# A change to a kernel

A Trainium2 kernel in raw Bass. Each change is traced through the code before it is run; then its result is given, and at the end why.

## The inputs

From the reference program:

~~~python
kernel_name = 'mk_decoder_preln_d2_seqx_r4_5f9f77'
~~~

The reference program's inputs, by name, type and shape:

~~~text
x: float32 [8, 112, 512]
ctx_2048: float32 [8, 375, 512]
mask_BxS2_ik0: int32 [8, 375]
mask_BxS2_bk0: bool [8, 375]
L0_attn_wq: float32 [512, 512]
L0_attn_bq: float32 [512]
L0_attn_wk: float32 [512, 512]
L0_attn_bk: float32 [512]
L0_attn_wv: float32 [512, 512]
L0_attn_bv: float32 [512]
L0_attn_wo: float32 [512, 512]
L0_attn_bo: float32 [512]
L0_xattn_Wq: float32 [512, 512]
L0_xattn_bq: float32 [512]
L0_xattn_Wk: float32 [512, 512]
L0_xattn_bk: float32 [512]
L0_xattn_Wv: float32 [512, 512]
L0_xattn_bv: float32 [512]
L0_xattn_Wo: float32 [512, 512]
L0_xattn_bo: float32 [512]
L0_xattn_ln_gamma: float32 [512]
L0_xattn_ln_beta: float32 [512]
L0_xattn_residual_scale: float32 []
L0_ffn_ln1_w: float32 [512]
L0_ffn_ln2_w: float32 [512]
L0_ffn_Wq: float32 [512, 4096]
L0_ffn_Wk: float32 [512, 512]
L0_ffn_Wv: float32 [512, 512]
L0_ffn_Wo: float32 [4096, 512]
L0_ffn_Wr: float32 [512, 32]
L0_ffn_expert_bias: float32 [32]
L0_ffn_Wg: float32 [32, 512, 256]
L0_ffn_Wu: float32 [32, 512, 256]
L0_ffn_Wd: float32 [32, 256, 512]
L0_ffn_Wsg: float32 [512, 256]
L0_ffn_Wsu: float32 [512, 256]
L0_ffn_Wsd: float32 [256, 512]
L1_attn_Wq: float32 [512, 512]
L1_attn_Wk: float32 [512, 512]
L1_attn_Wv: float32 [512, 512]
L1_attn_Wo: float32 [512, 512]
L1_attn_learnable_bias: float32 [32, 256]
L1_attn_softmax_offset: float32 [32]
L1_xattn_norm_w: float32 [512]
L1_xattn_wq: float32 [512, 512]
L1_xattn_wk: float32 [512, 512]
L1_xattn_wv: float32 [512, 512]
L1_xattn_wo: float32 [512, 512]
L1_xattn_wg: float32 [512, 512]
L1_ffn_w_gate: float32 [2048, 512]
L1_ffn_w_up: float32 [2048, 512]
L1_ffn_w_down: float32 [512, 2048]
~~~

## The kernel

This version passes the check below. Parts that the changes do not touch are left out, as marked.

~~~python
from collections import namedtuple
from contextlib import ExitStack, contextmanager
import numpy as np
import concourse.bass as bass
from concourse import mybir
F32 = mybir.dt.float32
F32R = mybir.dt.float32r
BF16 = mybir.dt.bfloat16
I32 = mybir.dt.int32
U8 = mybir.dt.uint8
ALU = mybir.AluOpType
ACT = mybir.ActivationFunctionType
AX_X = mybir.AxisListType.X
P = 128
B, S, D = 8, 112, 512
KC = D // P
T = B * S
NH = 2
HB = B // NH
HT = T // NH
# ... lines 21 to 26 left out
E_MOE, TOPK, EI = 32, 8, 256
NC = EI // P
NP_ = 3
# ... lines 30 to 35 stand in the diff
FFN = 2048
NG = 4
GQ = 8
PW = EW // NP_
CONSTS = {}
_at = 0
for _name, _w in (("ident", P), ("halves", 2), ("causal", S),
                  ("cos16", S), ("sin16", S), ("cos128", S), ("sin128", S), ("power", B)):
    CONSTS[_name] = (_at, _w)
    _at += _w
# ... lines 46 to 52 stand in the diff
ROWS = {}
_at = 0
for _name, _w in (("a_bv", D), ("a_bo", D), ("x_bv", D), ("x_bo", D), ("gamma", D), ("beta", D),
# ... lines 56 to 62 left out
def semaphores(nc, name):
    taken = []
    def sem(n):
        taken.append(nc.alloc_semaphore(f"{name}_{n}"))
        return taken[-1]
    yield sem
    nc.clear_and_free_semaphores(taken)
    nc.all_engine_barrier()
# ... lines 71 to 88 left out
def normalise(nc, g, name, src, kind, eps2=0.0, w=None, keep=None, early=None,
              first=False, ahead=()):
    with ExitStack() as ctx:
        def sb(n, shape):
            return ctx.enter_context(nc.sbuf_tensor(f"{name}_{n}", shape, F32))
        sem = ctx.enter_context(semaphores(nc, name))
# ... lines 95 to 97 left out
        stats = g.stats
# ... lines 99 to 104 left out
        stats_done, aggr_done, var_done, rstd_done, h_done = map(sem, ("stats", "aggr", "var", "rstd", "h"))
# ... lines 106 to 108 left out
        if early:
            early_in, early_hi, early_lo = map(sem, ("early_in", "early_hi", "early_lo"))
        block = ctx.enter_context(nc.Block())
        if early:
            @block.sync
            def _(sp):
                early.load(sp, early_in)
                for dst, src, arrived in ahead:
                    sp.dma_start(dst, src).then_inc(arrived, 16)
# ... lines 118 to 156 left out
        def _(pool):
            if kind != "rms":
                pool.wait_ge(var_done, 1)
                pool.tensor_tensor(rstd[:, :], var[:, :], g.const("power")[0:S, :], ALU.pow).then_inc(rstd_done, 1)
            if kind != "ln":
                pool.wait_ge(ms_done, 1)
                pool.tensor_tensor(rrms[:, :], ms[:, :], g.const("power")[0:S, :], ALU.pow).then_inc(rrms_done, 1)
            if early:
                early.split_low(pool, early_hi, early_lo)
# ... lines 166 to 181 left out
        def _(pe):
            for b in range(B):
                pe.wait_ge(ready, b + 1)
                if b >= 4:
                    pe.wait_ge(lo_done, b - 3)
                for k in range(KC):
                    t = pe.transpose(g.bank[b % 4][:, k * S:(k + 1) * S], y[:, b, k * P:(k + 1) * P],
                                     g.const("ident")[0:S, 0:S])
                t.then_inc(tr_done, 1)
# ... lines 191 to 194 left out
def project(nc, g, name, w_dram, M, out, weights, bias=None, scale=None, rope=None, value=None, also=None,
            early=None, meanwhile=None):
    with ExitStack() as ctx:
        def sb(n, shape, dt=F32):
            return ctx.enter_context(nc.sbuf_tensor(f"{name}_{n}", shape, dt))
        sem = ctx.enter_context(semaphores(nc, name))
# ... lines 201 to 205 left out
        if early:
            early_in, early_hi, early_lo = map(sem, ("early_in", "early_hi", "early_lo"))
# ... lines 208 to 221 left out
        block = ctx.enter_context(nc.Block())
# ... lines 223 to 391 left out
def self_attention(nc, g, name, x, qT, kT, v, heads, scale, bias, wo_dram, tables_dram, wo_bias=None, sink=None, bias_in=None,
                   halves=None):
    SG = heads // 16
# ... lines 395 to 397 left out
    with ExitStack() as ctx:
        def sb(n, shape, dt=F32):
            return ctx.enter_context(nc.sbuf_tensor(f"{name}_{n}", shape, dt))
        sem = ctx.enter_context(semaphores(nc, name))
# ... lines 402 to 420 left out
        block = ctx.enter_context(nc.Block())
# ... lines 422 to 428 left out
        def _(sp):
            sp.dma_start(wo[:, :, :], wo_dram).then_inc(wo_in, 16)
            sp.dma_start(tables[:, :], tables_dram).then_inc(tables_in, 16)
# ... lines 432 to 450 left out
        def _(act):
            def take_q(b):
                if b >= 2:
                    act.wait_ge(s_done, SG * (b - 1))
                for i in range(2):
                    act.activation(q_half[:, b % 2, i], qT[:, :, b * S:(b + 1) * S], ACT.Copy,
                                   scale=halves[:, i:i + 1]).then_inc(q_done, 1)
# ... lines 458 to 605 left out
def cross_attention(nc, g, name, x, qT, ctx_dram, context, w_hi, w_lo, wo_dram, kind, k_bias=None, v_bias=None,
# ... lines 607 to 610 left out
    with ExitStack() as ctx:
        def sb(n, shape, dt=F32):
            return ctx.enter_context(nc.sbuf_tensor(f"{name}_{n}", shape, dt))
        sem = ctx.enter_context(semaphores(nc, name))
# ... lines 615 to 628 left out
            stats = sb("stats", [S, 6])
# ... lines 630 to 641 left out
            one_row = sb("one_row", [P, S], BF16)
# ... lines 643 to 645 left out
        block = ctx.enter_context(nc.Block())
# ... lines 647 to 649 left out
        def _(sp):
            sp.dma_start(wo[:, :, :], wo_dram).then_inc(wo_in, 16)
            for b in range(1, B):
                if b > 1:
                    sp.wait_ge(c_lo_done, b - 1)
                sp.dma_start(c_raw[:, :, :], ctx_dram[b]).then_inc(c_in, 16)
# ... lines 656 to 760 left out
            def rows_of(b):
                dve.wait_ge(y_done, b + 1)
                if clip:
                    dve.scalar_tensor_tensor(y_rows[:, :], ps_y[0:S, :], norm.rs, norm.bo_rs,
                                             ALU.mult, ALU.add).then_inc(rows_done, 1)
                else:
                    dve.tensor_tensor(y_rows[:, :], ps_y[0:S, :], gate[:, b, :], ALU.mult).then_inc(rows_done, 1)
# ... lines 768 to 995 left out
def group_attention(nc, g, name, x2, q, kT, v, weights, wq_dram, wo_dram, rope, causal):
# ... lines 997 to 1001 left out
    scale = float(P) ** -0.5
    with ExitStack() as ctx:
        def sb(n, shape, dt=F32):
            return ctx.enter_context(nc.sbuf_tensor(f"{name}_{n}", shape, dt))
        sem = ctx.enter_context(semaphores(nc, name))
# ... lines 1007 to 1026 left out
        block = ctx.enter_context(nc.Block())
# ... lines 1028 to 1033 left out
        def unit_of(i):
            return i // UG, i // GQ % NH, i % GQ
# ... lines 1036 to 1319 left out
def moe(nc, g, name, x, x2, w, wr_dram, bias, consts_dram, w_dram, rows_dram, sums_dram):
    with ExitStack() as ctx:
        def sb(n, shape, dt=F32):
            return ctx.enter_context(nc.sbuf_tensor(f"{name}_{n}", shape, dt))
        sem = ctx.enter_context(semaphores(nc, name))
        mc = sb("consts", [P, NMCONST])
        y = sb("y", [S, B, D])
# ... lines 1327 to 1333 stand in the diff
        scT = sb("scT", [E_MOE, T])
        score = sb("score", [S, B, E_MOE])
        biased = sb("biased", [S, B, E_MOE])
        largest = sb("largest", [S, B, TOPK])
# ... lines 1338 to 1342 left out
        before = sb("before", [S, S], BF16)
        steps = sb("steps", [E_MOE, 2 * E_MOE], BF16)
        ones = sb("ones16", [S, S], BF16)
        over = sb("over", [E_MOE, T // P])
        nb = sb("nb", [E_MOE, 1])
        nb16 = sb("nb16", [E_MOE, P], BF16)
        first = sb("first", [S, E_MOE])
        key = sb("key", [S, B, E_MOE])
        place = sb("place", [S, B, TOPK])
        blk = sb("blk", [S, B, TOPK])
        row = sb("row", [S, B, TOPK])
# ... lines 1354 to 1360 stand in the diff
        idx = sb("idx", [P, NBC], I32)
        rows = sb("slot_rows", [P, 3, HR])
        zero = rows[:, 2, :]
        bT = sb("bT", [P, 2, KC, P])
        silu = sb("silu", [P, 2, EI])
        prod = sb("prod", [P, 2, EI])
        aT = sb("aT", [P, 2, NC, P])
        yb = sb("yb", [P, 2, D])
        ps_n, ps_r = g.bank[0:4], g.bank[4:6]
        ps_gu, ps_a, ps_d, ps_t = g.bank[0:2], g.bank[2], g.bank[3:5], g.bank[5:7]
        ps_c, ps_l = g.bank[5], g.bank[7]
        ps_pos = ps_c[0:S, 0:B * E_MOE].rearrange("p (b e) -> p b e", b=B)
        ps_cnt = ps_c[0:E_MOE, 256:258]
# ... lines 1374 to 1399 stand in the diff
            sp.dma_start(mc[:, :], consts_dram).then_inc(consts_in, 16)
# ... lines 1401 to 1432 stand in the diff
                                        ).then_inc(rows_in[n % 3], 16)
            def scatter(n):
                pool.wait_ge(yb_done, n + 1)
                if n >= 2:
                    pool.wait_ge(summed[n % 2], 16 * (n // 2))
                pool.indirect_dma_start(sums_dram[n % 2][:, :], bass.IndirectOffsetOnAxis(ap=idx[:, n:n + 1], axis=0),
                                        yb[:, n % 2, :], None, compute_op=ALU.add).then_inc(summed[n % 2], 16)
            pool.memset(zero, 0.0).then_inc(zero_set, 1)
# ... lines 1441 to 1443 left out
            for b in range(B):
                pool.tensor_tensor(x[:, b, :], x[:, b, :], x2[:, b, :], ALU.add).then_inc(x_done, 1)
            pool.wait_ge(idx_done, 2)
# ... lines 1447 to 1471 stand in the diff
                if u >= 2:
                    act.wait_ge(dn_done, u - 1)
                act.activation(aT[:, u % 2, :, 0:S], ps_a[:, u % 2 * EI:(u % 2 + 1) * EI]
                               .rearrange("p (c s) -> p c s", c=NC)[:, :, 0:S], ACT.Copy).then_inc(aT_done, 1)
# ... lines 1476 to 1482 stand in the diff
                act.wait_ge(tr_done, b + 1)
                act.activation(hT[:, :, b * S:(b + 1) * S],
                               ps_n[b % 4][:, 0:KC * S].rearrange("p (k s) -> p k s", k=KC), ACT.Copy).then_inc(hT_done, 1)
            for t in range(NH):
                act.wait_ge(sc_done, t + 1)
                act.activation(scT[:, t * HT:(t + 1) * HT], ps_r[t][0:E_MOE, 0:HT], ACT.Copy).then_inc(scT_done, 1)
# ... lines 1489 to 1525 stand in the diff
                                  ALU.add).then_inc(step, 1)
                dve.wait_ge(step, 1)
                for b in range(B):
                    dve.max(largest[:, b, :], biased[:, b, :]).then_inc(step, 1)
                for b in range(B):
                    dve.wait_ge(step, 2 + b)
                    dve.match_replace(replaced[:, b, :], largest[:, b, :], biased[:, b, :], NEG).then_inc(step, 1)
                dve.wait_ge(step, 1 + 2 * B)
# ... lines 1534 to 1541 left out
                dve.tensor_tensor(score[:, :, :], part[:, :, :], r_total[:, :].unsqueeze(2).broadcast_to([S, B, E_MOE]),
                                  ALU.mult).then_inc(step, 1)
            def count_blocks():
                dve.wait_ge(pos_done, 1)
                dve.tensor_copy(nb[:, :], ps_cnt[:, 0:1]).then_inc(nb_step, 1)
                dve.wait_ge(nb_step, 1)
                dve.tensor_scalar(over[:, :], mconst("blocks")[0:E_MOE], nb[:, 0:1], None, ALU.is_lt).then_inc(nb_step, 1)
                dve.wait_ge(nb_step, 2)
# ... lines 1550 to 1566 stand in the diff
                for b in range(B):
                    dve.max(place[:, b, :], key[:, b, :]).then_inc(key_step, 1)
                dve.wait_ge(key_step, 3 + B)
                dve.tensor_scalar(place[:, :, :], place[:, :, :], 1.0, None, ALU.subtract).then_inc(key_step, 1)
                dve.wait_ge(key_step, 4 + B)
                dve.tensor_scalar(blk[:, :, :], place[:, :, :], 1.0 / P, 0.498, ALU.mult, ALU.subtract).then_inc(key_step, 1)
                dve.wait_ge(key_step, 5 + B)
                dve.tensor_scalar(blk[:, :, :], blk[:, :, :], 12582912.0, 12582912.0, ALU.add, ALU.subtract
                                  ).then_inc(key_step, 1)
# ... lines 1576 to 1582 stand in the diff
                dve.wait_ge(list_done, B)
                dve.tensor_scalar(spare[:, :], ps_l[:, 0:NBC], 0.0, mconst("spare"), ALU.is_equal, ALU.mult
                                  ).then_inc(idx_done, 1)
                dve.wait_ge(idx_done, 1)
                dve.scalar_tensor_tensor(idx[:, :], ps_l[:, 0:NBC], -1.0, spare[:, :], ALU.add, ALU.add
                                         ).then_inc(idx_done, 1)
            for b in range(B):
                dve.bn_aggr(mv[:, b, :], g.stats[:, b, :]).then_inc(aggr_done, 1)
# ... lines 1591 to 1594 left out
            dve.memset(ones[:, :], 1.0).then_inc(c16_done, 1)
            dve.wait_ge(rrms_done, 1)
            for b in range(B):
                dve.scalar_tensor_tensor(y[:, b, :], x2[:, b, :], rrms[:, b:b + 1], w, ALU.mult, ALU.mult
                                         ).then_inc(y_done, 1)
# ... lines 1600 to 1605 stand in the diff
            prod_shared(1)
            add_shared(0)
            places()
# ... lines 1609 to 1635 stand in the diff
                dve.scalar_tensor_tensor(prod[:, u % 2, :], ps_gu[u % 2][:, EI:2 * EI],
# ... lines 1637 to 1648 stand in the diff
                                ).then_inc(aT_done, 1)
            for n in range(NBLK):
                prod_block(n)
# ... lines 1652 to 1669 stand in the diff
                for c in range(NC):
                    t = pe.transpose(ps_a[:, u % 2 * EI + c * P:u % 2 * EI + c * P + m], prod[0:m, u % 2, c * P:(c + 1) * P],
# ... lines 1672 to 1683 stand in the diff
                return o.then_inc(dn_done, 1)
# ... lines 1685 to 1696 stand in the diff
                o.then_inc(list_done, 1)
            for b in range(B):
                pe.wait_ge(y_done, b + 1)
# ... lines 1700 to 1706 left out
            for t in range(NH):
# ... lines 1708 to 1711 left out
                o.then_inc(sc_done, 1)
            for b in range(B):
                if b % HB == 0:
                    pe.wait_ge(scT_done, b // HB + 1)
                t = pe.transpose(g.bank[6][0:S, b * E_MOE:(b + 1) * E_MOE], scT[:, b * S:(b + 1) * S],
                                 g.const("ident")[0:E_MOE, 0:E_MOE])
            t.then_inc(sct_done, 1)
# ... lines 1719 to 1725 stand in the diff
                o = pe.matmul(ps_pos[:, b + 1:B, :], ones[:, :],
                              chosen[:, b, :].unsqueeze(1).broadcast_to([S, B - 1 - b, E_MOE]),
                              start=False, stop=(b == B - 2))
            for b in range(B):
                o = pe.matmul(ps_cnt, chosen[:, b, :], ones[:, 0:2], start=(b == 0), stop=(b == B - 1))
            o.then_inc(pos_done, 1)
            shared_down(0)
# ... lines 1733 to 1761 stand in the diff
                    pe.wait_ge(bT_done, n - 1)
# ... lines 1763 to 1811 stand in the diff
    with ExitStack() as ctx:
        def sb(n, shape, dt=F32):
            return ctx.enter_context(nc.sbuf_tensor(f"{name}_{n}", shape, dt))
        sem = ctx.enter_context(semaphores(nc, name))
        raw, w_hi, w_lo = weights
        silu = sb("silu", [P, NC, HT])
        prod = sb("prod", [P, NC, HT])
# ... lines 1819 to 1821 left out
        ps_g, ps_u, ps_d = g.bank[0:2], g.bank[2:4], g.bank[4:8]
# ... lines 1823 to 1825 left out
        block = ctx.enter_context(nc.Block())
# ... lines 1827 to 1839 left out
        def _(sp):
            def body(e, slot, first, last):
                if not first:
                    sp.wait_ge(lo_done, NP_ * e)
                    sp.dma_start(raw[:, :], w_dram[bass.ds(e, 1)].squeeze(0)).then_inc(raw_in, 16)
                if share is not None:
                    sp.wait_ge(sh_done, U * e + U)
                    sp.dma_start(share[:, slot, :],
                                 shares_dram[bass.ds(e, 1), :].squeeze(0).partition_broadcast(P)).then_inc(share_in[slot], 16)
            each_expert(sp, body)
# ... lines 1850 to 1922 left out
        def _(pe):
            def gate_up(e, slot, n):
# ... lines 1925 to 1933 left out
            def down(e, slot, t):
# ... lines 1935 to 1955 left out
def add_back(nc, g, name, x, acc, out=None):
    with semaphores(nc, name) as sem, nc.Block() as block:
        t_done, x_done, stored = map(sem, ("t", "x", "stored"))
        @block.tensor
        def _(pe):
            for b in range(B):
                if b >= 4:
                    pe.wait_ge(x_done, b - 3)
                for k in range(KC):
                    t = pe.transpose(g.bank[b % 4][0:S, k * P:(k + 1) * P], acc[:, k, b * S:(b + 1) * S], g.const("ident"))
                t.then_inc(t_done, 1)
        @block.vector
        def _(dve):
            for b in range(B):
                dve.wait_ge(t_done, b + 1)
                dve.tensor_tensor(x[:, b, :], g.bank[b % 4][0:S, :], x[:, b, :], ALU.add).then_inc(x_done, 1)
                if out is None:
                    dve.wait_ge(x_done, b + 1)
                    dve.bn_stats(g.stats[:, b, :], x[:, b, :])
        if out is not None:
            @block.sync
            def _(sp):
                for i in range(2):
                    sp.wait_ge(x_done, HB * (i + 1))
                    sp.dma_start(out[HB * i:HB * (i + 1)].rearrange("b s d -> s b d"), x[:, HB * i:HB * (i + 1), :]
                                 ).then_inc(stored, 16)
                sp.wait_ge(stored, 32)
@contextmanager
def transposed(nc, g, name):
    with nc.sbuf_tensor(f"{name}_hT_hi", [P, KC, T], F32R) as hi, nc.sbuf_tensor(f"{name}_hT_lo", [P, KC, T], F32R) as lo:
# ... lines 1986 to 1992 left out
def program(nc, a, out):
    with ExitStack() as ctx:
        def sb(n, shape, dt=F32):
            return ctx.enter_context(nc.sbuf_tensor(n, shape, dt))
        g = Shared()
        g.bank = [ctx.enter_context(nc.psum_tensor(f"bank{i}", [P, 512], F32)) for i in range(8)]
# ... lines 1999 to 2003 left out
        def row(n):
            at, width = ROWS[n]
            return rows0[:, at:at + width] if at < NROW0 else rows[:, at - NROW0:at - NROW0 + width]
        g.row = row
# ... lines 2008 to 2011 left out
        g.ones = sb("ones", [P, 32])
        g.stats = sb("stats", [S, B, 6])
        rs = sb("rs", [P, 1])
        m_rows = nc.dram_tensor("m_rows", (TROWS, HR), F32).ap()
        m_sums = [nc.dram_tensor(f"m_sum{i}", (TROWS, D), F32).ap() for i in range(2)]
        x_in = nc.alloc_semaphore("x_in")
        loaded = nc.alloc_semaphore("loaded")
        ready = nc.alloc_semaphore("ready")
        x_kv_in, x_ctx_in, y_kv_in, y_ctx_in, b_bias_in, y_mask_in = (
            nc.alloc_semaphore(n) for n in ("x_kv_in", "x_ctx_in", "y_kv_in", "y_ctx_in", "b_bias_in", "y_mask_in"))
# ... lines 2022 to 2026 left out
            def _(sp):
                sp.dma_start(x[:, :, :], a["x"].rearrange("b s d -> s b d")).then_inc(x_in, 16)
                sp.dma_start(consts[:, :], a["consts"]).then_inc(x_in, 16)
                sp.wait_ge(x_in, 32)
            @block.scalar
            def _(act):
                act.dma_start(pvec[:, :], a["pvec"]).then_inc(loaded, 16)
                act.dma_start(x_mask[:, :], a["x_mask"]).then_inc(loaded, 16)
                act.dma_start(y_mask[:, :], a["y_mask"]).then_inc(loaded, 16)
                act.wait_ge(x_in, 32)
                act.dma_start(rows0[:, :], a["rows"][0:NROW0].partition_broadcast(P)).then_inc(loaded, 16)
                act.dma_start(rows[:, :], a["rows"][NROW0:NROW].partition_broadcast(P)).then_inc(loaded, 16)
# ... lines 2039 to 2041 left out
                def _(dve):
                    dve.memset(g.ones[:, :], 1.0).then_inc(ready, 1)
                    dve.wait_ge(loaded, 16 * 5)
                    dve.tensor_scalar(x_high[:, :], x_mask[:, :], 0.5, 100.0, ALU.is_gt, ALU.mult).then_inc(ready, 1)
                    dve.tensor_copy(y_valid[:, :], y_mask[:, :]).then_inc(ready, 1)
                    dve.tensor_scalar(rs[:, :], g.row("res_scale"), 0.0, 0.3, ALU.max, ALU.min).then_inc(ready, 1)
                    dve.wait_ge(ready, 4)
                    dve.tensor_scalar(bo_rs[:, :], g.row("x_bo"), rs[:, 0:1], None, ALU.mult).then_inc(ready, 1)
                    dve.tensor_scalar(x_high[:, :], x_high[:, :], 50.0, None, ALU.subtract).then_inc(ready, 1)
# ... lines 2051 to 2053 left out
        def first_pair(w_dram, weights, reuses=False):
# ... lines 2055 to 2058 left out
        def expert_weights(st, name):
            return (st.enter_context(nc.sbuf_tensor(f"{name}_raw", [P, EW], F32)),
                    st.enter_context(nc.sbuf_tensor(f"{name}_w_hi", [P, 2, EW], F32R)),
                    st.enter_context(nc.sbuf_tensor(f"{name}_w_lo", [P, 2, EW], F32R)))
# ... lines 2063 to 2098 left out
        with nc.sbuf_tensor("f_x2", [S, B, D], F32) as x2:
            with ExitStack() as st:
# ... lines 2101 to 2105 left out
                with transposed(nc, g, "f"):
                    normalise(nc, g, "f_norm", x, "ln_rms", eps2=1e-5, w=g.row("ln1_w")[0:S], keep=x2,
                              early=first_pair(a["f_wk"], weights))
                    project(nc, g, "f_k", a["f_wk"], NG, kT, weights, rope=rope, value=(a["f_wv"], v, NG, P, None),
                            early=first_pair(a["f_wq"][0], weights, reuses=True))
                    with nc.sbuf_tensor("f_q", [P, GQ, T], F32) as q:
# ... lines 2112 to 2118 stand in the diff
            v = st.enter_context(nc.sbuf_tensor("b_v", [S, B, 2 * D], F32))
            bias = st.enter_context(nc.sbuf_tensor("b_bias", [S, 32, S], F32))
            with transposed(nc, g, "b"), ExitStack() as w:
                weights = weight_pair(w, "b")
                y_mask_row = w.enter_context(nc.sbuf_tensor("y_mask_row", [P, B * S2], U8))
# ... lines 2124 to 2173 left out
def packed(i):
# ... lines 2175 to 2186 left out
        at = np.arange(P) % half
# ... lines 2188 to 2195 left out
        to = np.arange(P)
# ... lines 2197 to 2202 left out
    def put_m(name, v):
        m[:v.shape[0], MCONSTS[name][0]:MCONSTS[name][0] + v.shape[1]] = v
    at = np.arange(P)
    put_m("count", np.tile(at[None, :], (P, 1)).astype(np.float32))
    put_m("before", (at[:S, None] < at[None, :S]).astype(np.float32))
    put_m("steps", np.concatenate([at[:E_MOE, None] < at[None, :E_MOE], at[:E_MOE, None] <= at[None, :E_MOE]],
                                  axis=1).astype(np.float32))
# ... lines 2210 to 2215 stand in the diff
         "norm_w": "L1_xattn_norm_w", "expert_bias": "L0_ffn_expert_bias", "offset": "L1_attn_softmax_offset",
         "res_scale": "L0_xattn_residual_scale"}
    order = np.arange(32).reshape(2, 2, 4, 2).transpose(0, 2, 1, 3).reshape(-1)
    o["rows"] = np.concatenate([np.reshape(i[r[n]][order] if n == "offset" else i[r[n]], -1) for n in ROWS])
    o["pvec"] = np.concatenate([i[n].reshape(KC, P).T for n in ("L0_attn_bq", "L0_attn_bk", "L0_xattn_bq", "L0_xattn_bk")],
# ... lines 2221 to 2263 left out
~~~

## The check

Each version is built for the chip and then run in the instruction-level simulator with its race detector on. The run must end, and the outputs must be finite and agree with the reference within bounds. A version can fail by a data race, a semaphore race, a deadlock, NaN or inf, wrong values, a read of memory that it has not written, or a refusal by the build. The simulator fills memory that was never written with NaN and refuses most reads of bytes that still belong to an earlier tile.

## Change 1, to the kernel above

~~~diff
--- before.py
+++ after.py
@@ -30,6 +30,7 @@
 NBLK = B * S * TOPK // P + E_MOE - 1
 NBC = NBLK + NBLK % 2
 RING = 4
+FRONT = 5
 TROWS = (T // P + 1) * P
 HR = D + E_MOE
 EW = 2 * KC * EI + NC * D
@@ -46,7 +47,8 @@
 NCONST = _at
 MCONSTS = {}
 _at = 0
-for _name, _w in (("count", P), ("before", S), ("steps", 2 * E_MOE), ("blocks", T // P), ("token", B), ("spare", 1)):
+for _name, _w in (("count", P), ("before", S), ("steps", 2 * E_MOE), ("blocks", T // P), ("token", B), ("spare", 1),
+                  ("id", 2), ("own", E_MOE)):
     MCONSTS[_name] = (_at, _w)
     _at += _w
 NMCONST = _at
@@ -1327,7 +1329,7 @@
         hT = sb("hT", [P, KC, T])
         wr = sb("wr", [P, KC, E_MOE])
         shared = sb("shared", [P, EW])
-        ring = sb("ring", [P, RING * EW])
+        ring = sb("ring", [P, (RING + 1) * EW])
         mv = sb("mv", [S, B, 2])
         ms = sb("ms", [S, B])
         rrms = sb("rrms", [S, B])
@@ -1354,7 +1356,17 @@
         ended = sb("ended", [E_MOE, 1])
         past = sb("past", [E_MOE, NBC], BF16)
         etab = sb("etab", [1, NBC], I32)
+        used = sb("used", [E_MOE, 1])
+        used16 = sb("used16", [E_MOE, 2], BF16)
+        rank = sb("rank", [E_MOE, 1])
+        ranked = sb("ranked", [E_MOE, E_MOE], BF16)
+        id16 = sb("id16", [E_MOE, 2], BF16)
+        ended16 = sb("ended16", [E_MOE, 2], BF16)
+        rtab = sb("rtab", [1, NBC], I32)
+        order = sb("order", [1, E_MOE], I32)
         ends = sb("ends", [1, E_MOE], I32)
+        to_slot = sb("to_slot", [1, E_MOE])
+        slots_at = sb("slots_at", [1, E_MOE], I32)
         one_row = sb("one_row", [S, 4, TOPK, P], F32R)
         one_blk = sb("one_blk", [S, 4, TOPK, NBC], F32R)
         spare = sb("spare", [P, NBC])
@@ -1374,26 +1386,38 @@
         ps_start = ps_c[0:S, 260:260 + 2 * E_MOE]
         ps_end = ps_c[0:E_MOE, 328:330]
         ps_etab = ps_c[0:E_MOE, 332:332 + NBC]
+        ps_rank = ps_c[0:E_MOE, 420:422]
+        ps_rtab = g.bank[6][0:2, 0:NBC]
+        ps_order = g.bank[6][0:2, 96:96 + E_MOE]
+        ps_ends = g.bank[6][0:2, 128:128 + E_MOE]
+        ps_used = g.bank[6][0:2, 160:160 + E_MOE]
         def mconst(n):
             return mc[:, MCONSTS[n][0]:MCONSTS[n][0] + MCONSTS[n][1]]
         (consts_in, wr_in, shared_in, ring_in, rows_set, tail_set, share_set, sums_set) = map(sem, (
             "consts_in", "wr_in", "shared_in", "ring_in", "rows_set", "tail_set", "share_set", "sums_set"))
-        spare_set, x_out = sem("spare_set"), sem("x_out")
+        early_in = sem("early_in")
+        late_in = [sem(f"late_in{h}") for h in range(B // 2)]
         rows_in = [sem(f"rows_in{i}") for i in range(3)]
         summed = [sem(f"summed{i}") for i in range(2)]
         (zero_set, c16_done, aggr_done, sq_done, ms_done, rrms_done, y_done, tr_done, hT_done, x_done) = map(sem, (
             "zero", "c16", "aggr", "sq", "ms", "rrms", "y", "tr", "hT", "x"))
-        (sc_done, scT_done, sct_done, sig_done, step, pos_done, nb_step, start_done, key_step, etab_mm, etab_done,
+        (sc_done, scT_done, sct_done, sig_done, step, pos_done, nb_step, start_done, key_step, etab_done,
          or_done, list_done, idx_done) = map(sem, (
-             "sc", "scT", "sct", "sig", "step", "pos", "nb_step", "start", "key_step", "etab_mm", "etab", "or",
+             "sc", "scT", "sct", "sig", "step", "pos", "nb_step", "start", "key_step", "etab", "or",
              "list", "idx"))
         (gu_done, silu_done, prod_done, at_done, aT_done, dn_done, add_done) = map(sem, (
             "gu", "silu", "prod", "at", "aT", "dn", "add"))
         (bt_done, bT_done, yb_done) = map(sem, ("bt", "bT", "yb"))
+        (tab_step, rank_mm, tab_mm, tabs_done, ob_done, row_done, first_sum, total_sum) = map(sem, (
+            "tab_step", "rank_mm", "tab_mm", "tabs", "ob", "row", "first_sum", "total_sum"))
         block = ctx.enter_context(nc.Block())
         STEP_MASK = 2 * B + 2
         STEP_SHARE = 2 * B + 6
-        NU = B + NBLK
+        LAST = (NBLK - 1) % 2
+        def unit_of(b):
+            return b if b < FRONT else NBLK + b
+        def added_by(u):
+            return min(u + 1, FRONT) + max(u - FRONT - NBLK + 1, 0)
         @block.sync
         def _(sp):
             sp.dma_start(wr[:, :, :], wr_dram).then_inc(wr_in, 16)
@@ -1401,32 +1425,39 @@
             sp.dma_start(shared[:, :], w_dram[E_MOE]).then_inc(shared_in, 16)
             sp.wait_ge(zero_set, 1)
             sp.dma_start(rows_dram[T:TROWS, :], zero).then_inc(tail_set, 16)
-            sp.dma_start(sums_dram[0][T:TROWS, :], zero[:, 0:D]).then_inc(spare_set, 16)
-            sp.dma_start(sums_dram[1].rearrange("(a p) d -> p a d", p=P),
-                         zero[:, 0:D].unsqueeze(1).broadcast_to([P, TROWS // P, D])).then_inc(sums_set, 16)
-            for e in range(RING):
-                if e:
-                    sp.wait_ge(ring_in, 16 * e)
-                sp.dma_start(ring[:, e * EW:(e + 1) * EW], w_dram[e]).then_inc(ring_in, 16)
+            for i in range(2):
+                sp.dma_start(sums_dram[i].rearrange("(a p) d -> p a d", p=P),
+                             zero[:, 0:D].unsqueeze(1).broadcast_to([P, TROWS // P, D])).then_inc(sums_set, 16)
             for b in range(B):
                 sp.wait_ge(y_done, b + 1)
                 sp.dma_start(rows_dram[b * S:(b + 1) * S, 0:D], y[:, b, :]).then_inc(rows_set, 16)
             sp.wait_ge(step, STEP_SHARE)
             sp.dma_start(rows_dram[0:T, D:HR].rearrange("(b s) e -> s b e", b=B), score[:, :, :]).then_inc(share_set, 16)
-            for b in range(B):
-                sp.wait_ge(add_done, b + 1)
-                sp.dma_start(sums_dram[0][b * S:(b + 1) * S, :], x[:, b, :]).then_inc(x_out, 16)
-            sp.wait_ge(etab_done, 2)
-            for e in range(RING, E_MOE):
-                last = sp.value_load(ends[0:1, e - RING:e - RING + 1], min_val=0, max_val=NBLK)
-                sp.wait_ge(ring_in, 16 * e)
-                sp.wait_ge(dn_done, last + B)
-                sp.dma_start(ring[:, e % RING * EW:(e % RING + 1) * EW], w_dram[e]).then_inc(ring_in, 16)
+            sp.wait_ge(tabs_done, 4)
+            for r in range(E_MOE):
+                if r >= RING:
+                    last = sp.value_load(ends[0:1, r - RING:r - RING + 1], min_val=0, max_val=NBLK)
+                expert = sp.value_load(order[0:1, r:r + 1], min_val=0, max_val=E_MOE - 1)
+                at = sp.value_load(slots_at[0:1, r:r + 1], min_val=0, max_val=RING * EW)
+                if r:
+                    sp.wait_ge(ring_in, 16 * r)
+                if r >= RING:
+                    sp.wait_ge(dn_done, last + FRONT)
+                sp.dma_start(ring[:, bass.ds(at, EW)], w_dram[bass.ds(expert, 1)].squeeze(0)).then_inc(ring_in, 16)
+            sp.wait_ge(ring_in, 16 * E_MOE)
+            for i, into in ((1 - LAST, y), (LAST, x2)):
+                sp.wait_ge(summed[i], 16 * ((NBLK + 1 - i) // 2))
+                if i == LAST:
+                    sp.wait_ge(x_done, B)
+                for h in range(B // 2):
+                    sp.dma_start(into[:, 2 * h:2 * h + 2, :],
+                                 sums_dram[i][2 * h * S:2 * (h + 1) * S, :].rearrange("(b s) d -> s b d", b=2)
+                                 ).then_inc(late_in[h] if i == LAST else early_in, 16)
         @block.gpsimd
         def _(pool):
             def gather(n):
                 if n >= 3:
-                    pool.wait_ge(prod_done, B + n - 2)
+                    pool.wait_ge(prod_done, FRONT + n - 2)
                     pool.wait_ge(bt_done, n - 2)
                 pool.indirect_dma_start(rows[:, n % 3, :], None, rows_dram[:, :],
                                         bass.IndirectOffsetOnAxis(ap=idx[:, n:n + 1], axis=0)
@@ -1447,25 +1478,20 @@
             pool.wait_ge(rows_set, 16 * B)
             pool.wait_ge(tail_set, 16)
             pool.wait_ge(share_set, 16)
-            pool.wait_ge(spare_set, 16)
-            pool.wait_ge(sums_set, 16)
+            pool.wait_ge(sums_set, 32)
             for n in range(3):
                 gather(n)
             for n in range(NBLK):
                 if n + 3 < NBLK:
                     gather(n + 3)
-                if n == 1:
-                    pool.wait_ge(x_out, 16 * B)
                 if n:
                     scatter(n - 1)
             scatter(NBLK - 1)
-            for i in range(2):
-                pool.wait_ge(summed[i], 16 * ((NBLK + 1 - i) // 2))
         @block.scalar
         def _(act):
             def silu_of(u):
                 act.wait_ge(gu_done, u + 1)
-                m = S if u < B else P
+                m = P if FRONT <= u < FRONT + NBLK else S
                 act.activation(silu[0:m, u % 2, :], ps_gu[u % 2][0:m, 0:EI], ACT.Silu).then_inc(silu_done, 1)
             def collect_a(u):
                 act.wait_ge(at_done, u + 1)
@@ -1476,7 +1502,7 @@
             def collect_rows(n):
                 act.wait_ge(bt_done, n + 1)
                 if n >= 2:
-                    act.wait_ge(gu_done, B + n - 1)
+                    act.wait_ge(gu_done, FRONT + n - 1)
                 act.activation(bT[:, n % 2], ps_t[n % 2][:, :].rearrange("p (k s) -> p k s", k=KC),
                                ACT.Copy).then_inc(bT_done, 1)
             for b in range(B):
@@ -1489,37 +1515,53 @@
             act.wait_ge(sct_done, 1)
             act.activation(score[:, :, :], g.bank[6][0:S, 0:B * E_MOE].rearrange("p (b e) -> p b e", b=B),
                            ACT.Sigmoid).then_inc(sig_done, 1)
+            def weigh_blocks(b):
+                act.wait_ge(ob_done, b + 1)
+                act.activation(one_blk[:, b % 4], one_blk[:, b % 4].bitcast(F32), ACT.Copy,
+                               scale=mconst("token")[0:S, b:b + 1]).then_inc(or_done, 1)
             silu_of(0)
-            for b in range(B):
-                if b + 1 < B:
-                    silu_of(b + 1)
-                collect_a(b)
+            silu_of(1)
+            collect_a(0)
+            silu_of(2)
+            collect_a(1)
+            silu_of(3)
+            collect_a(2)
+            weigh_blocks(0)
+            weigh_blocks(1)
+            silu_of(4)
+            collect_a(3)
+            for b in range(2, B):
+                weigh_blocks(b)
+            collect_a(4)
             collect_rows(0)
             for n in range(NBLK):
-                silu_of(B + n)
+                silu_of(FRONT + n)
                 if n + 1 < NBLK:
                     collect_rows(n + 1)
+            for b in range(FRONT, B):
+                silu_of(unit_of(b))
+                collect_a(unit_of(b))
         @block.vector
         def _(dve):
             def prod_shared(b):
-                dve.wait_ge(silu_done, b + 1)
-                if b >= 2:
-                    dve.wait_ge(at_done, b - 1)
-                dve.tensor_tensor(prod[0:S, b % 2, :], ps_gu[b % 2][0:S, EI:2 * EI], silu[0:S, b % 2, :],
+                u = unit_of(b)
+                dve.wait_ge(silu_done, u + 1)
+                if u >= 2:
+                    dve.wait_ge(at_done, u - 1)
+                dve.tensor_tensor(prod[0:S, u % 2, :], ps_gu[u % 2][0:S, EI:2 * EI], silu[0:S, u % 2, :],
                                   ALU.mult).then_inc(prod_done, 1)
             def add_shared(b):
-                dve.wait_ge(dn_done, b + 1)
+                u = unit_of(b)
+                dve.wait_ge(dn_done, u + 1)
                 dve.wait_ge(x_done, b + 1)
-                dve.tensor_tensor(x[:, b, :], ps_d[b % 2][0:S, :], x[:, b, :], ALU.add).then_inc(add_done, 1)
+                dve.tensor_tensor(x[:, b, :], ps_d[u % 2][0:S, :], x[:, b, :], ALU.add).then_inc(add_done, 1)
             def rows_of(b):
                 if b >= 4:
                     dve.wait_ge(list_done, b - 3)
                 dve.tensor_tensor(one_blk[:, b % 4], mconst("count")[0:S, 0:NBC].unsqueeze(1).broadcast_to([S, TOPK, NBC]),
-                                  blk[:, b, :].unsqueeze(2).broadcast_to([S, TOPK, NBC]), ALU.is_equal)
-                for j in range(TOPK):
-                    o = dve.tensor_scalar(one_row[:, b % 4, j, :], mconst("count")[0:S], row[:, b, j:j + 1],
-                                          mconst("token")[0:S, b:b + 1], ALU.is_equal, ALU.mult)
-                o.then_inc(or_done, 1)
+                                  blk[:, b, :].unsqueeze(2).broadcast_to([S, TOPK, NBC]), ALU.is_equal).then_inc(ob_done, 1)
+                dve.tensor_tensor(one_row[:, b % 4], mconst("count")[0:S].unsqueeze(1).broadcast_to([S, TOPK, P]),
+                                  row[:, b, :].unsqueeze(2).broadcast_to([S, TOPK, P]), ALU.is_equal).then_inc(row_done, 1)
             def choose():
                 dve.wait_ge(sig_done, 1)
                 dve.tensor_tensor(biased[:, :, :], score[:, :, :], bias.unsqueeze(1).broadcast_to([S, B, E_MOE]),
@@ -1550,17 +1592,23 @@
                 dve.tensor_reduce(nb[:, :], over[:, :], AX_X, ALU.add).then_inc(nb_step, 1)
                 dve.wait_ge(nb_step, 3)
                 dve.tensor_copy(nb16[:, :], nb[:, :].broadcast_to([E_MOE, P])).then_inc(nb_step, 1)
+                dve.tensor_scalar(used[:, :], nb[:, :], 0.5, None, ALU.is_gt).then_inc(tab_step, 1)
+                dve.tensor_scalar(used16[:, :], nb[:, :].broadcast_to([E_MOE, 2]), 0.5, None, ALU.is_gt).then_inc(tab_step, 1)
             def places():
                 dve.wait_ge(start_done, 1)
                 dve.tensor_scalar(first[:, :], ps_start[:, 0:E_MOE], float(P), 1.0, ALU.mult, ALU.add).then_inc(key_step, 1)
-                dve.tensor_copy(ends[:, :], ps_start[0:1, E_MOE:2 * E_MOE]).then_inc(etab_done, 1)
                 dve.tensor_copy(ended[:, :], ps_end[:, 0:1]).then_inc(nb_step, 1)
+                dve.tensor_copy(ended16[:, :], ps_end[:, 0:2]).then_inc(tab_step, 1)
+                dve.tensor_copy(rank[:, :], ps_rank[:, 0:1]).then_inc(tab_step, 1)
                 dve.wait_ge(key_step, 1)
                 dve.tensor_tensor(key[:, :, :], ps_pos, first[:, :].unsqueeze(1).broadcast_to([S, B, E_MOE]),
                                   ALU.add).then_inc(key_step, 1)
                 dve.wait_ge(nb_step, 5)
                 dve.tensor_scalar(past[:, :], mconst("count")[0:E_MOE, 0:NBC], ended[:, 0:1], None,
                                   ALU.is_ge).then_inc(nb_step, 1)
+                dve.wait_ge(tab_step, 4)
+                dve.tensor_scalar(ranked[:, :], mconst("count")[0:E_MOE, 0:E_MOE], rank[:, 0:1], used[:, 0:1],
+                                  ALU.is_equal, ALU.mult).then_inc(tab_step, 1)
                 dve.wait_ge(key_step, 2)
                 dve.tensor_tensor(key[:, :, :], key[:, :, :], chosen[:, :, :], ALU.mult).then_inc(key_step, 1)
                 dve.wait_ge(key_step, 3)
@@ -1576,7 +1624,15 @@
                 dve.wait_ge(key_step, 6 + B)
                 dve.scalar_tensor_tensor(row[:, :, :], blk[:, :, :], -float(P), place[:, :, :], ALU.mult, ALU.add
                                          ).then_inc(key_step, 1)
-                dve.wait_ge(etab_mm, 1)
+                dve.wait_ge(tab_mm, 1)
+                dve.tensor_scalar(to_slot[:, :], ps_used[0:1, :], float(EW), None, ALU.mult).then_inc(tab_step, 1)
+                dve.tensor_copy(order[:, :], ps_order[0:1, :]).then_inc(tabs_done, 1)
+                dve.tensor_copy(ends[:, :], ps_ends[0:1, :]).then_inc(tabs_done, 1)
+                dve.wait_ge(tab_step, 6)
+                dve.tensor_tensor(to_slot[:, :], to_slot[:, :], mconst("own")[0:1, :], ALU.mult).then_inc(tab_step, 1)
+                dve.tensor_scalar(rtab[:, :], ps_rtab[0:1, :], float(E_MOE - 1), None, ALU.min).then_inc(tabs_done, 1)
+                dve.wait_ge(tab_step, 7)
+                dve.tensor_scalar(slots_at[:, :], to_slot[:, :], float(RING * EW), None, ALU.add).then_inc(tabs_done, 1)
                 dve.tensor_scalar(etab[:, :], ps_etab[0:1, :], float(E_MOE - 1), None, ALU.min).then_inc(etab_done, 1)
                 dve.wait_ge(key_step, 7 + B)
             def indices():
@@ -1600,6 +1656,7 @@
             dve.wait_ge(consts_in, 16)
             dve.tensor_copy(before[:, :], mconst("before")[0:S]).then_inc(c16_done, 1)
             dve.tensor_copy(steps[:, :], mconst("steps")[0:E_MOE]).then_inc(c16_done, 1)
+            dve.tensor_copy(id16[:, :], mconst("id")[0:E_MOE]).then_inc(c16_done, 1)
             choose()
             prod_shared(0)
             count_blocks()
@@ -1609,27 +1666,21 @@
             prod_shared(2)
             add_shared(1)
             rows_of(0)
+            rows_of(1)
             prod_shared(3)
             add_shared(2)
-            rows_of(1)
             rows_of(2)
+            rows_of(3)
+            rows_of(4)
             prod_shared(4)
             add_shared(3)
-            rows_of(3)
-            rows_of(4)
-            prod_shared(5)
-            add_shared(4)
             rows_of(5)
             rows_of(6)
             rows_of(7)
-            prod_shared(6)
-            add_shared(5)
             indices()
-            prod_shared(7)
-            add_shared(6)
-            add_shared(7)
+            add_shared(4)
             def prod_block(n):
-                u = B + n
+                u = FRONT + n
                 expert = dve.value_load(etab[0:1, n:n + 1], min_val=0, max_val=E_MOE - 1)
                 dve.wait_ge(silu_done, u + 1)
                 dve.wait_ge(at_done, u - 1)
@@ -1637,12 +1688,12 @@
                                          rows[:, n % 3, bass.ds(expert + D, 1)], silu[:, u % 2, :],
                                          ALU.mult, ALU.mult).then_inc(prod_done, 1)
             def collect_y(n):
-                dve.wait_ge(dn_done, B + n + 1)
+                dve.wait_ge(dn_done, FRONT + n + 1)
                 if n >= 2:
                     dve.wait_ge(summed[n % 2], 16 * (n // 2))
-                dve.tensor_copy(yb[:, n % 2, :], ps_d[(B + n) % 2][:, :]).then_inc(yb_done, 1)
+                dve.tensor_copy(yb[:, n % 2, :], ps_d[(FRONT + n) % 2][:, :]).then_inc(yb_done, 1)
             def collect_block(n):
-                u = B + n
+                u = FRONT + n
                 dve.wait_ge(at_done, u + 1)
                 dve.wait_ge(dn_done, u - 1)
                 dve.tensor_copy(aT[:, u % 2], ps_a[:, u % 2 * EI:(u % 2 + 1) * EI].rearrange("p (c s) -> p c s", c=NC)
@@ -1652,18 +1703,46 @@
                 if n:
                     collect_y(n - 1)
                 collect_block(n)
+            def add_first(b):
+                dve.wait_ge(add_done, b + 1)
+                dve.tensor_tensor(x[:, b, :], x[:, b, :], y[:, b, :], ALU.add).then_inc(first_sum, 1)
+            def add_last(b):
+                dve.wait_ge(late_in[b // 2], 16)
+                dve.wait_ge(first_sum, b + 1)
+                dve.tensor_tensor(x[:, b, :], x[:, b, :], x2[:, b, :], ALU.add).then_inc(total_sum, 1)
+                dve.wait_ge(total_sum, b + 1)
+                dve.bn_stats(g.stats[:, b, :], x[:, b, :])
             collect_y(NBLK - 1)
+            prod_shared(5)
+            dve.wait_ge(early_in, 16 * (B // 2))
+            for b in range(FRONT):
+                add_first(b)
+            add_shared(5)
+            prod_shared(6)
+            add_first(5)
+            for b in range(3):
+                add_last(b)
+            prod_shared(7)
+            add_last(3)
+            add_shared(6)
+            add_first(6)
+            add_last(4)
+            add_last(5)
+            add_shared(7)
+            add_first(7)
+            add_last(6)
+            add_last(7)
         @block.tensor
         def _(pe):
             def gate_up(u, lhs, weights):
-                m = S if u < B else P
+                m = P if FRONT <= u < FRONT + NBLK else S
                 if u >= 2:
                     pe.wait_ge(prod_done, u - 1)
                 for k in range(KC):
                     o = pe.matmul(ps_gu[u % 2][0:m, :], lhs(k), weights(2 * EI * k), start=(k == 0), stop=(k == KC - 1))
                 o.then_inc(gu_done, 1)
             def turn_a(u):
-                m = S if u < B else P
+                m = P if FRONT <= u < FRONT + NBLK else S
                 pe.wait_ge(prod_done, u + 1)
                 if u >= 2:
                     pe.wait_ge(aT_done, u - 1)
@@ -1672,12 +1751,12 @@
                                      g.const("ident")[0:m, 0:m])
                 t.then_inc(at_done, 1)
             def down(u, weights):
-                m = S if u < B else P
+                m = P if FRONT <= u < FRONT + NBLK else S
                 pe.wait_ge(aT_done, u + 1)
                 if u >= 2:
-                    pe.wait_ge(add_done, min(u - 1, B))
-                if u >= B + 2:
-                    pe.wait_ge(yb_done, u - B - 1)
+                    pe.wait_ge(add_done, added_by(u - 2))
+                if u >= FRONT + 2:
+                    pe.wait_ge(yb_done, min(u - FRONT - 1, NBLK))
                 for c in range(NC):
                     o = pe.matmul(ps_d[u % 2][0:m, :], aT[:, u % 2, c, 0:m], weights(2 * KC * EI + c * D),
                                   start=(c == 0), stop=(c == NC - 1))
@@ -1685,12 +1764,13 @@
             def shared_w(at):
                 return shared[:, at:at + D]
             def shared_up(b):
-                gate_up(b, lambda k: hT[:, k, b * S:(b + 1) * S], shared_w)
+                gate_up(unit_of(b), lambda k: hT[:, k, b * S:(b + 1) * S], shared_w)
             def shared_down(b):
-                turn_a(b)
-                down(b, shared_w)
+                turn_a(unit_of(b))
+                down(unit_of(b), shared_w)
             def lists(b):
                 pe.wait_ge(or_done, b + 1)
+                pe.wait_ge(row_done, b + 1)
                 for j in range(TOPK):
                     o = pe.matmul(ps_l[:, 0:NBC], one_row[:, b % 4, j, :], one_blk[:, b % 4, j, :],
                                   start=(b == 0 and j == 0), stop=(b == B - 1 and j == TOPK - 1))
@@ -1719,7 +1799,7 @@
             pe.wait_ge(shared_in, 16)
             shared_up(0)
             shared_up(1)
-            pe.wait_ge(c16_done, 3)
+            pe.wait_ge(c16_done, 4)
             pe.wait_ge(step, STEP_MASK)
             pe.matmul(ps_pos, before[:, :], chosen[:, :, :], start=True, stop=False)
             for b in range(B - 1):
@@ -1733,29 +1813,30 @@
             shared_up(2)
             pe.wait_ge(nb_step, 4)
             pe.matmul(ps_start, nb16[:, 0:S], steps[:, :], start=True, stop=True)
-            pe.matmul(ps_end, steps[:, E_MOE:2 * E_MOE], nb16[:, 0:2], start=True, stop=True).then_inc(start_done, 1)
+            pe.matmul(ps_end, steps[:, E_MOE:2 * E_MOE], nb16[:, 0:2], start=True, stop=True)
+            pe.wait_ge(tab_step, 2)
+            pe.matmul(ps_rank, steps[:, 0:E_MOE], used16[:, :], start=True, stop=True).then_inc(start_done, 1)
             shared_down(1)
             pe.wait_ge(nb_step, 6)
-            pe.matmul(ps_etab, ones[0:E_MOE, 0:E_MOE], past[:, :], start=True, stop=True).then_inc(etab_mm, 1)
+            pe.wait_ge(tab_step, 5)
+            pe.matmul(ps_etab, ones[0:E_MOE, 0:E_MOE], past[:, :], start=True, stop=True)
+            pe.matmul(ps_rtab, used16[:, :], past[:, :], start=True, stop=True)
+            pe.matmul(ps_order, id16[:, :], ranked[:, :], start=True, stop=True)
+            pe.matmul(ps_ends, ended16[:, :], ranked[:, :], start=True, stop=True)
+            pe.matmul(ps_used, ones[0:E_MOE, 0:2], ranked[:, :], start=True, stop=True).then_inc(tab_mm, 1)
             shared_up(3)
             shared_down(2)
             lists(0)
+            lists(1)
             shared_up(4)
             shared_down(3)
-            lists(1)
             lists(2)
-            shared_up(5)
-            shared_down(4)
             lists(3)
             lists(4)
-            shared_up(6)
-            shared_down(5)
             lists(5)
             lists(6)
             lists(7)
-            shared_up(7)
-            shared_down(6)
-            shared_down(7)
+            shared_down(4)
             def turn_rows(n):
                 pe.wait_ge(rows_in[n % 3], 16 * (n // 3 + 1))
                 if n >= 2:
@@ -1763,49 +1844,28 @@
                 for k in range(KC):
                     t = pe.transpose(ps_t[n % 2][:, k * P:(k + 1) * P], rows[:, n % 3, k * P:(k + 1) * P], g.const("ident"))
                 t.then_inc(bt_done, 1)
-            pe.wait_ge(etab_done, 2)
+            pe.wait_ge(tabs_done, 4)
+            pe.wait_ge(etab_done, 1)
             turn_rows(0)
             slots = []
             for n in range(NBLK):
-                expert = pe.value_load(etab[0:1, n:n + 1], min_val=0, max_val=E_MOE - 1)
-                slot = pe.snap(expert % RING * EW)
+                rank_now = pe.value_load(rtab[0:1, n:n + 1], min_val=0, max_val=E_MOE - 1)
+                slot = pe.snap(rank_now % RING * EW)
                 slots.append(slot)
-                pe.wait_ge(ring_in, expert * 16 + 16)
+                pe.wait_ge(ring_in, rank_now * 16 + 16)
                 pe.wait_ge(bT_done, n + 1)
-                gate_up(B + n, lambda k: bT[:, n % 2, k, :], lambda at: ring[:, bass.ds(slot + at, D)])
+                gate_up(FRONT + n, lambda k: bT[:, n % 2, k, :], lambda at: ring[:, bass.ds(slot + at, D)])
                 if n + 1 < NBLK:
                     turn_rows(n + 1)
                 if n:
-                    down(B + n - 1, lambda at: ring[:, bass.ds(slots[n - 1] + at, D)])
-                turn_a(B + n)
-            down(B + NBLK - 1, lambda at: ring[:, bass.ds(slots[NBLK - 1] + at, D)])
-def sum_back(nc, g, name, x, sums_dram):
-    with ExitStack() as ctx:
-        t = ctx.enter_context(nc.sbuf_tensor(f"{name}_t", [S, B, D], F32))
-        sem = ctx.enter_context(semaphores(nc, name))
-        x_in = [sem(f"x_in{h}") for h in range(B // 2)]
-        t_in = [sem(f"t_in{h}") for h in range(B // 2)]
-        added = sem("added")
-        block = ctx.enter_context(nc.Block())
-        def pair(ap, h):
-            return ap[2 * h * S:2 * (h + 1) * S, :].rearrange("(b s) d -> s b d", b=2)
-        @block.sync
-        def _(sp):
-            for h in range(B // 2):
-                sp.dma_start(x[:, 2 * h:2 * h + 2, :], pair(sums_dram[0], h)).then_inc(x_in[h], 16)
-        @block.scalar
-        def _(act):
-            for h in range(B // 2):
-                act.dma_start(t[:, 2 * h:2 * h + 2, :], pair(sums_dram[1], h)).then_inc(t_in[h], 16)
-        @block.vector
-        def _(dve):
-            for b in range(B):
-                if b % 2 == 0:
-                    dve.wait_ge(x_in[b // 2], 16)
-                    dve.wait_ge(t_in[b // 2], 16)
-                dve.tensor_tensor(x[:, b, :], x[:, b, :], t[:, b, :], ALU.add).then_inc(added, 1)
-                dve.wait_ge(added, b + 1)
-                dve.bn_stats(g.stats[:, b, :], x[:, b, :])
+                    down(FRONT + n - 1, lambda at: ring[:, bass.ds(slots[n - 1] + at, D)])
+                turn_a(FRONT + n)
+            down(FRONT + NBLK - 1, lambda at: ring[:, bass.ds(slots[NBLK - 1] + at, D)])
+            shared_up(FRONT)
+            for b in range(FRONT, B):
+                if b + 1 < B:
+                    shared_up(b + 1)
+                shared_down(b)
 def experts(nc, g, name, w_dram, E, acc, weights, shares_dram=None):
     U = NH * NC
     DT = NH * KC
@@ -2112,7 +2172,6 @@
                         group_attention(nc, g, "f_att", x2, q, kT, v, weights, a["f_wq"], a["f_wo"], rope, causal)
             moe(nc, g, "m", x, x2, g.row("ln2_w")[0:S], a["m_wr"], g.row("expert_bias")[0:S], a["m_consts"],
                 a["m_w"], m_rows, m_sums)
-        sum_back(nc, g, "m_add", x, m_sums)
         y_bias = ctx.enter_context(nc.sbuf_tensor("y_bias", [P, B * S2], BF16))
         with ExitStack() as st:
             qk = st.enter_context(nc.sbuf_tensor("b_qk", [P, 2 * KC, T], F32))
@@ -2210,6 +2269,8 @@
     put_m("blocks", np.tile(np.arange(T // P)[None, :] * P, (P, 1)).astype(np.float32))
     put_m("token", at[:, None] + 1.0 + S * np.arange(B)[None, :])
     put_m("spare", at[:, None] + T + 1.0)
+    put_m("id", np.tile(at[:, None], (1, 2)).astype(np.float32))
+    put_m("own", np.tile((np.arange(E_MOE) % RING - RING)[None, :], (P, 1)).astype(np.float32))
     o["m_consts"] = m
     r = {"a_bv": "L0_attn_bv", "a_bo": "L0_attn_bo", "x_bv": "L0_xattn_bv", "x_bo": "L0_xattn_bo",
          "gamma": "L0_xattn_ln_gamma", "beta": "L0_xattn_ln_beta", "ln1_w": "L0_ffn_ln1_w", "ln2_w": "L0_ffn_ln2_w",
~~~

### Trace

1. Hunks in order.
   - Constants: `FRONT = 5`; `m_consts` gains "id" (2) and "own" (32).
   - `ring` grows from 4 to 5 slots. Eleven small tensors appear: `used`, `used16`, `rank`, `ranked`, `id16`, `ended16`, `rtab`, `order`, `to_slot`, `slots_at`, with `ends` kept.
   - PSUM: `ps_rank` in bank 5; `ps_rtab`, `ps_order`, `ps_ends`, `ps_used` in bank 6.
   - Semaphores: `etab_mm`, `spare_set`, `x_out` go; `early_in`, `late_in`, `tab_step`, `tab_mm`, `tabs_done`, `ob_done`, `row_done` and others come.
   - SP: zeroes both sums, loads the ring by rank, reads the sums back into `y` and `x2`.
   - Pool: `sums_set` 32, no final waits.
   - ACT: `weigh_blocks`. DVE and PE: shared units 5 to 7 move behind the blocks. `sum_back` is removed.

2. Numbers: NBLK = 56 + 31 = 87, NBC = 88, EW = 3072. Units 0..4 are shared, 5..91 are blocks, and 92..94 are shared (`NBLK + b`). LAST = 86 % 2 = 0.

3. Do the tables mean what the loads need? `ps_rank[e]` sums `used16[k]` over k < e, an exclusive rank. `ranked[e, r]` is 1 only for the used expert of rank r. Then `ps_order`, `ps_ends` and `ps_used` give id, end and presence by rank. `slots_at` = 12288 + 3072·used·(r%4 − 4): r = 5 used gives 3072, unused gives 12288. The slice end is at most 15360 = 5·EW, the new ring width. Ids to 31 and ends to 87 are exact in bf16.

4. PSUM for the tables. `ps_etab` ends at column 420, where `ps_rank` starts. Bank 6 holds 0:88, 96:128, 128:160, 160:192. Its older data, the score transposes, was read by the Sigmoid before `choose`, and PE reaches the tables through later DVE counts. Each new product is a single start/stop matmul. The Trainium skill says a first matmul clears bits and not data, so neighbours survive. DVE reads of bank 5 (`first`, `ended`, `ended16`, `rank`, `ps_pos`) lie before `nb_step` 6 and `tab_step` 5, for which PE waits. `turn_rows(0)` in bank 5 waits for `etab_done` 1, and `turn_rows(1)` in bank 6 follows `tabs_done` 4. No collision there.

5. `tab_step`: used 1, used16 2, ended16 3, rank 4, ranked 5, to_slot 6 and 7. PE's wait for 2 precedes `start_done`, which gates 3. All increments are DVE's. `c16_done` now reaches 4 through ones, before, steps, id16, and PE waits for 4. Closed.

6. Ring reuse. For r = 4, SP waits `ring_in` 64 and `dn_done` `ends[0] + 5`; unit `5 + ends[0] − 1` is the last user of slot 0, so the count is exact. In the middle, rank r waits for rank r−4's end; that down comes after gate_up of rank r−3 only, which is already loaded, so no cycle. Unused ranks load expert 0 into slot 4, with `ends` 0 or an earlier expert's end. Blocks past the total take rank = number used, wait for its dummy load, and read slot nused%4, still full when at least four experts are used. With 32 used, the cap 31 reads slot 3. The last wait is 512.

7. Does the early schedule hang? DVE `places` needs `tab_mm`; PE gets there after down(1), needing prod 2 and aT 2; ACT gives aT 2 after silu(2), whose gate_up(2) PE has issued. Next, `rows_of(0)`, `rows_of(1)` need no wait; ACT weighs 0 and 1 before silu(4), and PE runs lists 0, 1 before up(4). `rows_of(4)` needs `list_done` 1, `rows_of(7)` needs 4; lists(3) follows down(3), with ACT's `weigh_blocks(3)` after collect_a(3). `indices` needs 8 lists, then down(4), then `add_shared(4)`. It runs through.

8. `weigh_blocks` scales `one_blk` in place on ACT. ACT never waits for `consts_in`, so is the token read ordered? `ob_done` comes from DVE after its own `consts_in` wait, which closes it. Rewriting waits for `list_done b−3`. PE waits for both `or_done` and `row_done`. Values up to 896 need 10 bits and formerly passed through F32R as well.

9. Unit counters. down(7) waits `yb_done` 1 (unit 5 = block 0). down(92): add 5, yb 86; down(93): yb 87; down(94): `added_by(92)` = 6. `turn_a(5)` follows down(4), `turn_a(92)` follows down(91), so `aT_done` changes hands between ACT and DVE in order. gather(n) waits prod `5+n−2`, the end of block n−3. bT reuse waits gu `5+n−1`, right for block n−2.

10. Tail. PE: up(92), up(93) with prod 92, down(92), up(94) with prod 93, down(93), down(94). DVE: prod(92), early sums, `add_shared(5)`, prod(93), `add_last` 0..2, prod(94). The late loads depend on `summed[0]` = 16·44, thus on yb 87, already given. `summed[1]` = 16·43 matches 43 odd blocks. No cycle.

11. Are `y` and `x2` free when SP overwrites them? The DMAs reading `y` completed before Pool's `rows_set` wait, and `summed` descends from it. `x2` is last read by Pool's adds; SP waits `x_done` 8. DVE waits for all 64 of `early_in`, and `late_in` has one semaphore per pair. Pool waits for both zeroings at 32 before gathering over `zero`. The sum is x + x2 + shared + both accumulators, as before. `bn_stats` follows `total_sum`.

12. Space. moe's printed tensors with about 2.6 KB assumed for lines 1338 to 1342 come to about 168,500 bytes. `x` and `x2` add 32,768 and constants about 2,800, about 204,000 together. The rows cost about 6,400 if only the second group is live, giving near 210,400 against about 208 KiB (the Trainium skill's usable size). If `rows0` (12,288) is also live it would not fit, yet the old version would then stand at about 210,000 plus the masks and `bo_rs`. The separate `rows0` suggests an early release, but those lines are left out. The total cannot be closed.

13. Forecast: the riskiest new access is the dynamic ring write, closed by `sp.wait_ge(dn_done, last + FRONT)`. No ordering or value fault was found. The residual risk is a refusal for SBUF space from the fifth slot.

Verdict before the run: it passes the check (chance of passing: 77 in 100).

### Result

The version passed the check. It also gave the right result on a Trainium2 chip.

## Why change 1 passed

A near version failed with a semaphore race:

~~~text
SemaphoreRace: DVE (I-16552) waits for semaphore $117 m_sum_in0 >= 16, which can be met by SP (I-12879) (incremented it to 16) and also by SP (I-12882) (incremented it to 64): on hardware the wait may pass after either.
~~~

From that version to this one:

~~~diff
--- before.py
+++ after.py
@@ -1396,5 +1396,6 @@
         (consts_in, wr_in, shared_in, ring_in, rows_set, tail_set, share_set, sums_set) = map(sem, (
             "consts_in", "wr_in", "shared_in", "ring_in", "rows_set", "tail_set", "share_set", "sums_set"))
-        sum_in = [sem("sum_in0"), sem("sum_in1")]
+        early_in = sem("early_in")
+        late_in = [sem(f"late_in{h}") for h in range(B // 2)]
         rows_in = [sem(f"rows_in{i}") for i in range(3)]
         summed = [sem(f"summed{i}") for i in range(2)]
@@ -1452,5 +1453,5 @@
                     sp.dma_start(into[:, 2 * h:2 * h + 2, :],
                                  sums_dram[i][2 * h * S:2 * (h + 1) * S, :].rearrange("(b s) d -> s b d", b=2)
-                                 ).then_inc(sum_in[i], 16)
+                                 ).then_inc(late_in[h] if i == LAST else early_in, 16)
         @block.gpsimd
         def _(pool):
@@ -1707,5 +1708,5 @@
                 dve.tensor_tensor(x[:, b, :], x[:, b, :], y[:, b, :], ALU.add).then_inc(first_sum, 1)
             def add_last(b):
-                dve.wait_ge(sum_in[LAST], 16 * (b // 2 + 1))
+                dve.wait_ge(late_in[b // 2], 16)
                 dve.wait_ge(first_sum, b + 1)
                 dve.tensor_tensor(x[:, b, :], x[:, b, :], x2[:, b, :], ALU.add).then_inc(total_sum, 1)
@@ -1714,5 +1715,5 @@
             collect_y(NBLK - 1)
             prod_shared(5)
-            dve.wait_ge(sum_in[1 - LAST], 16 * (B // 2))
+            dve.wait_ge(early_in, 16 * (B // 2))
             for b in range(FRONT):
                 add_first(b)
~~~

The easiest place to break is the new read-back of `sums_dram` inside `moe`. SP issues four DMAs into `x2` with no wait between them, and `add_last(b)` consumes them pair by pair. The kernel gives each pair its own semaphore, `late_in[h] if i == LAST else early_in`. The line `dve.wait_ge(late_in[b // 2], 16)` can therefore be met only by the full count of the DMA that wrote that pair.

The near version put all four on `sum_in[i]` and waited for `16 * (b // 2 + 1)`. With `LAST` = 86 % 2 = 0 that is the `m_sum_in0` of the message. DVE's wait for 16 could be met by SP I-12879 or by SP I-12882. These are likely the first and last of the four loads, since they reach 16 and 64.

The deciding rule is in both the message and the Trainium skill's DMA page: DMAs in flight together need not finish in order, and engine increments of a later one can fill an earlier threshold. On a chip `x2` could then be read before its pair has landed (not run). `early_in` still serves four DMAs, but DVE waits for all of them, `16 * (B // 2)` = 64, so no partial count is used.

The shared ring semaphore is safe for another reason: SP waits `16 * r` before it issues load r.

The trace in hindsight. The forecast was right. Step 11 decided it, with "`late_in` has one semaphore per pair" and "DVE waits for all 64 of `early_in`"; it did not spell out that unordered DMA completion makes this necessary. One count is false: step 1 says eleven small tensors appear, but it names ten and the diff adds ten; nothing rests on that count. Recounted: ring end 5·3072 = 15360, `ps_etab` 332 + 88 = 420, `down(94)` waits add 6 and yb 87, and `summed` 44 and 43 agree with the code. Step 12 rested on left-out lines: a guessed 2.6 KB for part of `moe`, and the lifetime of `rows0`. The pass settles that open doubt, as the build found room for the fifth slot.

To carry over. When a change lets several DMAs run at once and a consumer takes their results piece by piece, check that each partial wait has its own semaphore, or that every increment it does not count is ordered after the wait or after the increments it counts; with neither, one shared by all is sound only for a wait on the full total.
